# A change to a kernel

A Trainium2 kernel in raw Bass. Each change is traced through the code before it is run; then its result is given, and at the end why.

## The inputs

The reference program's inputs, by name, type and shape:

~~~text
x: float32 [64, 2048, 24, 12]
L0_conv_pe_w: float32 [2048, 768]
L0_conv_pe_b: float32 [768]
L0_conv_ln_g: float32 [768]
L0_conv_ln_b: float32 [768]
L0_conv_in_w: float32 [768, 3072]
L0_conv_conv_w: float32 [1536, 1, 3]
L0_conv_conv_b: float32 [1536]
L0_conv_A_log: float32 [1536, 16]
L0_conv_xproj_w: float32 [1536, 80]
L0_conv_dtproj_w: float32 [48, 1536]
L0_conv_dtproj_b: float32 [1536]
L0_conv_D_param: float32 [1536]
L0_conv_out_w: float32 [1536, 2048]
L1_conv_pe_w: float32 [2048, 768]
L1_conv_pe_b: float32 [768]
L1_conv_ln_g: float32 [768]
L1_conv_ln_b: float32 [768]
L1_conv_in_w: float32 [768, 3072]
L1_conv_conv_w: float32 [1536, 1, 3]
L1_conv_conv_b: float32 [1536]
L1_conv_A_log: float32 [1536, 16]
L1_conv_xproj_w: float32 [1536, 80]
L1_conv_dtproj_w: float32 [48, 1536]
L1_conv_dtproj_b: float32 [1536]
L1_conv_D_param: float32 [1536]
L1_conv_out_w: float32 [1536, 2048]
L2_conv_pe_w: float32 [2048, 768]
L2_conv_pe_b: float32 [768]
L2_conv_ln_g: float32 [768]
L2_conv_ln_b: float32 [768]
L2_conv_in_w: float32 [768, 3072]
L2_conv_conv_w: float32 [1536, 1, 3]
L2_conv_conv_b: float32 [1536]
L2_conv_A_log: float32 [1536, 16]
L2_conv_xproj_w: float32 [1536, 80]
L2_conv_dtproj_w: float32 [48, 1536]
L2_conv_dtproj_b: float32 [1536]
L2_conv_D_param: float32 [1536]
L2_conv_out_w: float32 [1536, 2048]
L3_conv_pe_W: float32 [2048, 768]
L3_conv_pe_b: float32 [768]
L3_conv_ln_g: float32 [768]
L3_conv_ln_b: float32 [768]
L3_conv_in_W: float32 [768, 3072]
L3_conv_conv_w: float32 [1536, 1, 3]
L3_conv_conv_b: float32 [1536]
L3_conv_xproj_W: float32 [1536, 80]
L3_conv_dt_W: float32 [48, 1536]
L3_conv_dt_b: float32 [1536]
L3_conv_A_log: float32 [1536, 16]
L3_conv_D_param: float32 [1536]
L3_conv_out_W: float32 [1536, 2048]
~~~

## The kernel

This version passes the check below. Parts that the changes do not touch are left out, as marked.

~~~python
from contextlib import ExitStack
import numpy as np
import concourse.bass as bass
from concourse import mybir
ALU = mybir.AluOpType
ACT = mybir.ActivationFunctionType
AX = mybir.AxisListType
F32 = mybir.dt.float32
BF16 = mybir.dt.bfloat16
P = 128
LAYERS = 4
B, C, H, W = 64, 2048, 24, 12
PIX = H * W
G3 = 3
T = G3 * G3
HID, INNER, STATE, RANK = 768, 1536, 16, 48
EPS = 1e-5
GN_GROUPS = 32
CJ = C // P
KH = HID // P
KI = INNER // P
DBC = RANK + 2 * STATE
HALVES = 2
HB = B // HALVES
TOK = HB * T
QB = 4
QG = B // QB
HG = HB // QB
CHUNKS = 4
JC = CJ // CHUNKS
CHUNK = JC * TOK
PACK = JC * QB * T
NQ = 4
NS = STATE // NQ
NDA, NST = 2, 3
STEPS = KI * NQ
MT = 4
XB = QB
FREE = 1
V_PEB, V_G, V_B = 0, KH, 2 * KH
V_CW = 3 * KH
V_CB = V_CW + 3 * KI
V_DTB = V_CB + KI
V_D = V_DTB + KI
V_A = V_D + KI
NV = V_A + KI * STATE
C_ID, C_BLK, C_ONE = 0, P, 2 * P
C_RS, C_PS, C_LE, C_EN, C_IE = (3 * P + T * n for n in range(5))
NC = 3 * P + 5 * T
# ... lines 50 to 63 left out
    py = np.kron(np.eye(G3), np.ones((1, H // G3))) / (H // G3)
# ... lines 65 to 85 left out
BACK_STEP = [1 + j * 19 // 16 for j in range(CJ)]
CHUNK_STEP = [BACK_STEP[c * JC + JC - 1] for c in range(CHUNKS)]
SUM_STEP = [n + 2 for n in CHUNK_STEP]
GN_STEP = SUM_STEP[-1] + 1
VEC_STEP = GN_STEP
PE_STEP = [GN_STEP + 2 + m * 10 // 6 for m in range(KH)]
LN_STEP = PE_STEP[-1] + 1
IN_STEP = [LN_STEP + 4 + i * 8 // 12 for i in range(KI)]
TANH_STEP = IN_STEP[-1] + 1
XP_STEP = TANH_STEP + 1
DT_STEP = [[XP_STEP + 1, 4, 10][m // MT] for m in range(KI)]
Z_STEP = [2 * NQ * (m // 2) + m % 2 for m in range(KI)]
assert DT_STEP[0] < STEPS
def on(n, steps):
    return [i for i, at in enumerate(steps) if at == n]
class Plan:
    def __init__(self, back, here, front):
        self.steps = []
        for n in range(STEPS):
            todo = []
            if back:
                todo += [("out", j) for j in on(n, BACK_STEP)]
            if here:
                todo += [("dt", m) for m in on(n, DT_STEP) if m >= MT]
            if front:
                todo += [("pe", m) for m in on(n, PE_STEP)]
                todo += [("in", i) for i in on(n, IN_STEP)]
                todo += [("xp", i) for i in range(2) if n == XP_STEP]
                todo += [("dt", m) for m in on(n, DT_STEP) if m < MT]
            if here:
                todo += [("z", m) for m in on(n, Z_STEP)]
            self.steps.append(todo)
        every = [e for todo in self.steps for e in todo]
        self.product = {e: i for i, e in enumerate(e for e in every if e[0] in ("out", "dt", "pe", "in"))}
        self.chunks = [e for e in every if e[0] in ("out", "pe", "xp") or (e[0] in ("in", "z") and e[1] % 2 == 0)]
        self.chunk = {e: i for i, e in enumerate(self.chunks)}
        assert len(self.product) % 2 == 0 and len(self.chunks) % 2 == 0
        self.pairs = len(self.product) // 2, len(self.chunks) // 2
FIRST, SLOT_0, MIDDLE, SLOT_LAST, ENDING = (Plan(*which) for which in (
    (False, False, True), (False, True, True), (True, True, True), (True, True, False), (True, False, False)))
class Order:
    def __init__(self, eng, sem):
        self.eng, self.sem, self.base, self.k = eng, sem, 0, 0
    def done(self, ins):
        ins.then_inc(self.sem, 1)
        self.k += 1
    def wait(self):
        self.eng.wait_ge(self.sem, self.base + self.k)
    def link(self, ins):
        self.done(ins)
        self.wait()
    def loop(self, start, end, per):
        return _OrderLoop(self, start, end, per)
class _OrderLoop:
    def __init__(self, order, start, end, per):
        self.o, self.start, self.end, self.per = order, start, end, per
    def __enter__(self):
# ... lines 143 to 177 left out
FUNCTIONALS = 20
# ... lines 179 to 215 left out
    esum = sb("esum", [P, QB], F32)
# ... lines 217 to 232 left out
        def _(sp):
            sp.dma_start(con[:], con_d).then_inc(con_full, 16)
            def load(image, i):
                sp.dma_start(xb[:, i, :], xv[bass.ds(image, 1)].rearrange("o p n -> (o p) n")).then_inc(x_full[i], 16)
            for i in range(XB):
                load(i, i)
            with sp.Fori(0, QG - 1) as g:
                for i in range(XB):
                    sp.wait_ge(x_summed, g * QB + i + 1)
                    sp.wait_ge(x_squared, FREE + (g * QB + i + 1) * 2)
                    load((g + 1) * QB + i, i)
        @block.gpsimd
        def _(pool):
            pool.sem_inc(stage_free, FREE)
            pool.wait_ge(zero_set, 1)
            for h in range(HALVES):
                for c in range(CHUNKS):
                    pool.dma_start(s_d[h, c], zero[:]).then_inc(zero_stored, 16)
            with pool.Fori(0, QG) as g:
                pool.wait_ge(staged, g + 1)
                pool.sem_inc(pool_steps, 1)
                pool.dma_start(pr_d[bass.ds(g, 1)].rearrange("o p a n -> (o p) (a n)"),
                               stage[:].rearrange("p a j b k -> p (a j b k)")).then_inc(stored, 16)
                pool.wait_ge(stored, (g + 1) * 16)
                pool.sem_inc(stage_free, 1)
            pool.wait_ge(zero_stored, 16 * HALVES * CHUNKS)
            pool.wait_ge(stored, 16 * QG)
        @block.scalar
        def _(act):
            half = CJ * PIX // 2
            act.sem_inc(x_squared, FREE)
            with act.Fori(0, QG) as g:
                for i in range(QB):
                    act.wait_ge(x_full[i], (g + 1) * 16)
                    for n in range(2):
                        act.wait_ge(x_squared, FREE + (g * QB + i) * 2 + n)
                        act.activation(junk[:, 0:half], xb[:, i, n * half:(n + 1) * half], ACT.Square,
                                       accum_out=sumsq[:, bass.ds(g * QB + i, 1), n:n + 1]).then_inc(x_squared, 1)
                act.wait_ge(staged, g + 1)
                act.activation(sq_r[:], stage[:, 0].rearrange("p j b k -> p (j b k)"), ACT.Square).then_inc(r_squared, 1)
# ... lines 273 to 332 left out
def layers(nc, sb, ps, sem, con_d, vec_d, pe_d, in_d, xp_d, dt_d, out_d, pr_d, s_d, bc_d, cperp):
# ... lines 334 to 343 left out
    hid = sb("hid", [P, 2, KH * TOK], F32)
    zs = sb("zs", [P, 2, TOK], F32)
    zt = sb("zt", [P, 2, TOK], F32)
# ... lines 347 to 356 left out
    ldr = [ld[:, (2 + k) * CHUNK:(3 + k) * CHUNK] for k in range(2)]
    tok = ld[:, 0:KH * TOK]
    tok2 = ld[:, 2 * CHUNK:2 * CHUNK + KH * TOK]
    mm_ps = ps("mm_ps", [P, 2, 512], F32)
    y_ps = ps("y_ps", [P, 2, 512], F32)
    gm_ps = ps("gm_ps", [P, 512], F32)
    ge_ps = ps("ge_ps", [P, 512], F32)
    ln_ps = ps("ln_ps", [P, 512], F32)
    z_ps = ps("z_ps", [P, 512], F32)
    xp_ps = ln_ps
    con_full = sem("con_full")
    vec_full = sem("vec_full")
# ... lines 369 to 372 left out
    bc_stored = sem("bc_stored")
    bc_full = [sem(f"bc_full{q}") for q in range(NQ)]
    mm_done = sem("mm_done")
    mm_free = [sem(f"mm_free{i}") for i in range(2)]
    p_sum, r_sum, r_sq = sem("p_sum"), sem("r_sum"), sem("r_sq")
    ge_done = sem("ge_done")
    gn_var, gn_std = sem("gn_var"), sem("gn_std")
# ... lines 380 to 382 left out
    tok_centred, tok_sq, tok_normed = sem("tok_centred"), sem("tok_sq"), sem("tok_normed")
    h_ready = sem("h_ready")
    xs_mid, conv_tanh, u_ready = sem("xs_mid"), sem("conv_tanh"), sem("u_ready")
    z_done, z_tanh, z_free = sem("z_done"), sem("z_tanh"), sem("z_free")
    xp_done, dbc_ready = sem("xp_done"), sem("dbc_ready")
    dtw_full = sem("dtw_full")
    sp_ready, delta_ready = sem("sp_ready"), sem("delta_ready")
# ... lines 390 to 399 left out
    LAST = LAYERS * HALVES - 1
    GROUPS = KI // MT
    def chunk4(buf):
        return buf.rearrange("p (g j n) -> p g j n", j=JC, n=QB * T)
    class Slot:
        def __init__(self, plan, s, l, h, pairs, back, here, front):
            self.plan, self.s, self.l, self.h = plan, s, l, h
            self.products, self.chunks = pairs
            self.back, self.here, self.front = back, here, front
        def made(self, *e):
            return 2 * self.products + self.plan.product[e] + 1
        def bank(self, *e):
            n = self.plan.product[e]
            return n % 2, self.products + n // 2
        def used(self, *e):
            n = self.plan.product[e]
            return self.products + (n + 2) // 2, self.products + (n + 1) // 2
        def weights(self, *e):
            n = self.plan.chunk[e]
            return n % 2, self.chunks + n // 2 + 1
    def each_slot(run, loop):
        def after(*plans):
            return tuple(sum(p.pairs[i] for p in plans) for i in range(2))
        def middle(s):
            return tuple(a + (s - 1) * b for a, b in zip(after(FIRST, SLOT_0), MIDDLE.pairs))
        run(Slot(FIRST, -1, None, 1, (0, 0), None, None, 0))
        run(Slot(SLOT_0, 0, 0, 0, after(FIRST), None, 0, 0))
        with loop(0, LAYERS - 1) as l:
            run(Slot(MIDDLE, l * 2 + 1, l, 1, middle(l * 2 + 1), l, l, l + 1))
            run(Slot(MIDDLE, l * 2 + 2, l + 1, 0, middle(l * 2 + 2), l, l + 1, l + 1))
        run(Slot(SLOT_LAST, LAST, LAYERS - 1, 1, middle(LAST), LAYERS - 1, LAYERS - 1, None))
        run(Slot(ENDING, LAST + 1, None, 0, tuple(a + b for a, b in zip(middle(LAST), SLOT_LAST.pairs)), LAYERS - 1, None, None))
    def row(w, l, chunk):
        w = w[l] if isinstance(l, int) else w[bass.ds(l, 1)].rearrange("a c p n -> (a c) p n")
        return w[chunk]
    with nc.Block() as block:
        @block.sync
        def _(sp):
            def finished(t, e):
                kind, i = e
                if kind == "xp":
                    return xp_done, 2 * (t.s + 1) + i + 1
                if kind == "z":
                    return z_done, t.s * KI + i + 2
                return mm_done, t.made(kind, i + (kind == "in"))
            def run(t):
                plan = t.plan
                for n, e in enumerate(plan.chunks):
                    kind, i = e
                    if e == ("xp", 0):
                        if t.here is not None:
                            sp.wait_ge(mm_done, t.made("dt", KI - 1))
                        sp.dma_start(dtw[:], row(dt_d, t.front, 0)).then_inc(dtw_full, 16)
                    if n >= 2:
                        sp.wait_ge(*finished(t, plan.chunks[n - 2]))
                    elif plan is ENDING:
                        sp.wait_ge(z_done, LAST * KI + KI - 2 * (1 - n))
                    elif plan is not FIRST:
                        sp.wait_ge(xp_done, 2 * t.s + n + 1)
                    w_d, l, c = {"out": (out_d, t.back, i), "pe": (pe_d, t.front, i), "in": (in_d, t.front, i // 2),
                                 "xp": (xp_d, t.front, i), "z": (in_d, t.here, KI // 2 + i // 2)}[kind]
                    src = row(w_d, l, c)
                    sp.dma_start(wring[:, n % 2, 0:src.shape[1]], src).then_inc(w_full[n % 2], 16)
            each_slot(run, sp.Fori)
        @block.gpsimd
        def _(pool):
            pool.dma_start(con[:], con_d).then_inc(con_full, 16)
            def move(dst, src):
                pool.sem_inc(pool_steps, 1)
                return pool.dma_start(dst, src)
            def load_s(h, c):
                move(lds[:, c % 2, :], s_d[h, c]).then_inc(s_full[c % 2], 16)
            def load_pr(h, c):
                for a, buf in ((1, ldp[c % 2]), (0, ldr[c % 2])):
                    move(buf.rearrange("p (g n) -> p g n", n=PACK),
                         pr_d[h * HG:(h + 1) * HG, :, a, c * PACK:(c + 1) * PACK].rearrange("g p n -> p g n")
                         ).then_inc(pr_full[c % 2], 16)
            def state(t, s, h):
                front = t.front is not None
                if front:
                    if t.back is not None:
                        pool.wait_ge(yhat_ready, FREE + s - 1)
                    src = vec_d[t.front] if isinstance(t.front, int) else vec_d[bass.ds(t.front, 1)].rearrange("a p n -> (a p) n")
                    move(vec[:, h, :], src).then_inc(vec_full, 16)
                load_s(h, 0)
                load_s(h, 1)
                if front:
                    if t.here is not None:
                        pool.wait_ge(h_ready, s)
                    load_pr(h, 0)
                    load_pr(h, 1)
                for c in range(CHUNKS):
                    if t.back is not None:
                        for k, uses in enumerate(t.used("out", c * JC + JC - 1)):
                            pool.wait_ge(mm_free[k], FREE + uses)
                        move(s_d[h, c], lds[:, c % 2, :]).then_inc(s_stored[c % 2], 16)
                        pool.wait_ge(s_stored[c % 2], ((s - 2) * 2 + c // 2 + 1) * 16)
                    if front:
                        pool.wait_ge(r_sum, s * CHUNKS + c + 1)
                        pool.wait_ge(ge_done, s * CHUNKS + c + 1)
                    if c + 2 < CHUNKS:
                        load_s(h, c + 2)
                        if front:
                            load_pr(h, c + 2)
            def spread(s, h):
                pool.wait_ge(dbc_ready, s + 1)
                move(bc_d[h], dbc[RANK:DBC, :]).then_inc(bc_stored, 16)
                pool.wait_ge(bc_stored, (s + 1) * 16)
                for q in range(NQ):
                    if not isinstance(s, int) or s > 0:
                        pool.wait_ge(sc_ready, s * STEPS - NQ + q + 1)
                    for a in range(2):
                        r = slice(a * STATE + q * NS, a * STATE + (q + 1) * NS)
                        move(bc[:, r, :], bc_d[h, r, :].unsqueeze(0).broadcast_to([P, NS, TOK])).then_inc(bc_full[q], 16)
            def run(t):
                state(t, t.s + 1, 1 - t.h)
                if t.front is not None:
                    spread(t.s + 1, 1 - t.h)
            each_slot(run, pool.Fori)
        @block.tensor
        def _(pe):
# ... lines 521 to 526 left out
            def product(t, e, ksteps, lhs, rhs):
                k, uses = t.bank(*e)
                pe.wait_ge(mm_free[k], FREE + uses)
                for n in range(ksteps):
                    ins = pe.matmul(mm_ps[:, k, 0:TOK], lhs(n), rhs(n), start=(n == 0), stop=(n == ksteps - 1))
                ins.then_inc(mm_done, 1)
            def weights(t, *e):
                k, uses = t.weights(*e)
                pe.wait_ge(w_full[k], uses * 16)
                return wring[:, k, :]
            def project(t, e):
# ... lines 538 to 567 left out
                    product(t, e, 1, lambda n: dtw[:, i * P:(i + 1) * P], lambda n: dbc[0:RANK, :])
                if kind == "z":
                    w = weights(t, kind, i - i % 2)[:, i % 2 * KH * P:]
                    pe.wait_ge(z_free, FREE + s * KI + i)
                    for n in range(KH):
                        ins = pe.matmul(z_ps[:, 0:TOK], w[:, n * P:(n + 1) * P], hid[:, h, n * TOK:(n + 1) * TOK],
                                        start=(n == 0), stop=(n == KH - 1))
                    ins.then_inc(z_done, 1)
            def norm_sums(s, h, n):
                for c in on(n, SUM_STEP):
                    pe.wait_ge(p_sum, s * CHUNKS + c + 1)
                    pv = xy[:, h, c * CHUNK:(c + 1) * CHUNK].rearrange("p (g j b k) -> p g j b k", j=JC, b=QB, k=T)
                    for j in range(JC):
                        pe.matmul(gm_ps[:, 0:HB], blk, pv[:, :, j, :, 0], start=(c == 0 and j == 0),
                                  stop=(c == CHUNKS - 1 and j == JC - 1))
                    pe.wait_ge(r_sq, s * CHUNKS + c + 1)
                    rv = chunk4(ldr[c % 2])
                    for j in range(JC):
                        ins = pe.matmul(ge_ps[:, 0:TOK], blk, rv[:, :, j, :], start=(c == 0 and j == 0),
                                        stop=(c == CHUNKS - 1 and j == JC - 1))
                    ins.then_inc(ge_done, 1)
                for when, src, there in ((LN_STEP + 1, tok, tok_biased), (LN_STEP + 2, tok2, tok_sq)):
                    if n == when:
                        pe.wait_ge(there, s + 1)
                        for m in range(KH):
                            ins = pe.matmul(ln_ps[:, 0:TOK], one, src[:, m * TOK:(m + 1) * TOK], start=(m == 0),
                                            stop=(m == KH - 1))
                        ins.then_inc(ln_sum, 1)
            def state_sum(s, n):
                m, q = n // NQ, n % NQ
                if q == 0:
                    pe.wait_ge(y_free[m % 2], FREE + s * (KI // 2) + m // 2)
                pe.wait_ge(sc_ready, s * STEPS + n + 1)
                for t in range(NS // 2):
                    ins = pe.matmul(y_ps[:, m % 2, 0:TOK], ident, st[:, n % NST, t * TOK:(t + 1) * TOK],
                                    start=(q == 0 and t == 0), stop=(q == NQ - 1 and t == NS // 2 - 1))
                ins.then_inc(sc_used[n % NST], 1)
            def run(t):
                for n in range(STEPS):
                    if t.front is not None:
                        norm_sums(t.s + 1, 1 - t.h, n)
                    for e in t.plan.steps[n]:
                        project(t, e)
                    if t.here is not None:
                        state_sum(t.s, n)
            each_slot(run, pe.Fori)
        @block.scalar
        def _(act):
            o = Order(act, own_a)
            def step_sizes(t, s, h, g):
                if g == 0:
                    act.wait_ge(u_ready, s + 1)
                for m in range(g * MT, (g + 1) * MT):
                    k = t.bank("dt", m)[0]
                    act.wait_ge(mm_done, t.made("dt", m))
                    act.activation(xy[:, h, m * TOK:(m + 1) * TOK], mm_ps[:, k, 0:TOK], ACT.Identity,
                                   bias=vec[:, h, V_DTB + m:V_DTB + m + 1]).then_inc(mm_free[k], 1)
                for k, uses in enumerate(t.used("dt", (g + 1) * MT - 1)):
                    act.wait_ge(mm_free[k], FREE + uses)
                act.wait_ge(delta_ready, FREE + s * GROUPS + g)
                o.link(act.activation(softp[:], xy[:, h, g * MT * TOK:(g + 1) * MT * TOK], ACT.Abs))
                o.link(act.activation(softp[:], softp[:], ACT.Exp, scale=-1.0))
                act.activation(softp[:], softp[:], ACT.Ln, bias=1.0).then_inc(sp_ready, 1)
            def front_step(t, s, h, n):
                if n == VEC_STEP:
                    act.wait_ge(vec_full, (s + 1) * 16)
                    o.done(act.activation(half_cw[:], vec[:, h, V_CW:V_CW + 4 * KI], ACT.Copy, scale=0.5))
                    o.link(act.activation(neg_a[:, h, :], vec[:, h, V_A:V_A + KI * STATE], ACT.Exp))
                    o.link(act.activation(neg_a[:, h, :], neg_a[:, h, :], ACT.Copy, scale=-1.0))
                for c in on(n, CHUNK_STEP):
                    act.wait_ge(r_sum, s * CHUNKS + c + 1)
                    act.activation(ldr[c % 2], ldr[c % 2], ACT.Square).then_inc(r_sq, 1)
                if n == GN_STEP:
                    act.wait_ge(gn_var, s + 1)
                    act.activation(small[:, 3, :], small[:, 3, :], ACT.Sqrt).then_inc(gn_std, 1)
                if n == LN_STEP:
                    act.wait_ge(tok_points, s + 1)
                    for m in range(KH):
                        v = tok[:, m * TOK:(m + 1) * TOK]
                        ins = act.activation(v, v, ACT.Identity, bias=vec[:, h, V_PEB + m:V_PEB + m + 1])
                    ins.then_inc(tok_biased, 1)
                if n == LN_STEP + 1:
                    act.wait_ge(tok_centred, s + 1)
                    act.activation(tok2, tok, ACT.Square).then_inc(tok_sq, 1)
                if n == LN_STEP + 2:
                    act.wait_ge(ln_sum, 2 * s + 2)
                    act.activation(rexp[:], ln_ps[:, 0:TOK], ACT.Sqrt, bias=EPS).then_inc(ln_std, 1)
                    act.wait_ge(tok_normed, s + 1)
                    for m in range(KH):
                        v = slice(m * TOK, (m + 1) * TOK)
                        ins = act.activation(hid[:, h, v], tok[:, v], ACT.Identity, scale=vec[:, h, V_G + m:V_G + m + 1],
                                             bias=vec[:, h, V_B + m:V_B + m + 1])
                    ins.then_inc(h_ready, 1)
                for i in on(n, IN_STEP):
                    act.wait_ge(mm_done, t.made("in", i))
                    act.activation(us[:, h, i * TOK:(i + 1) * TOK], mm_ps[:, t.bank("in", i)[0], 0:TOK], ACT.Identity,
                                   scale=half_cw[:, i * 3 + 1:i * 3 + 2],
                                   bias=half_cw[:, i + 3 * KI:i + 3 * KI + 1]).then_inc(xs_mid, 1)
                if n == TANH_STEP:
                    for k, uses in enumerate(t.used("in", KI - 1)):
                        act.wait_ge(mm_free[k], FREE + uses)
                    act.activation(xy[:, h, 0:KI * TOK], us[:, h, :], ACT.Tanh).then_inc(conv_tanh, 1)
                if n == XP_STEP:
                    act.wait_ge(xp_done, 2 * s + 2)
                    act.activation(dbc[:], xp_ps[0:DBC, 0:TOK], ACT.Copy).then_inc(dbc_ready, 1)
                if n == DT_STEP[0]:
                    step_sizes(t, s, h, 0)
            def factors(s, h, n, func, bias):
# ... lines 676 to 678 left out
                if n % (MT * NQ) == 0:
                    act.wait_ge(delta_ready, FREE + s * GROUPS + n // (MT * NQ) + 1)
                act.wait_ge(dA_free[n % NDA], FREE + s * (STEPS // NDA) + n // NDA)
                d = xy[:, h, m * TOK:(m + 1) * TOK].rearrange("p (b t) -> p b t", t=T)[:, :, 1:T]
                for t in range(NS):
# ... lines 684 to 697 left out
            def run(t):
                here = t.here is not None
                if here:
                    ahead(t.s, t.l, t.h, 0)
                for n in range(STEPS):
                    if here and n + 1 < STEPS:
                        ahead(t.s, t.l, t.h, n + 1)
                    if here:
                        for m in on(n, Z_STEP):
                            act.wait_ge(z_done, t.s * KI + m + 1)
                            act.activation(zt[:, m % 2, :], z_ps[:, 0:TOK], ACT.Tanh, scale=0.5).then_inc(z_tanh, 1)
                        for g in range(1, GROUPS):
                            if n == DT_STEP[g * MT]:
                                step_sizes(t, t.s, t.h, g)
                    if t.front is not None:
                        front_step(t, t.s + 1, 1 - t.h, n)
            each_slot(run, lambda a, b: o.loop(a, b, HALVES * (3 + 2 * GROUPS)))
        @block.vector
        def _(dve):
            o = Order(dve, own_d)
            for k in range(2):
                dve.sem_inc(mm_free[k], FREE)
                dve.sem_inc(y_free[k], FREE)
            dve.sem_inc(yhat_ready, FREE)
            dve.sem_inc(z_free, FREE)
            dve.sem_inc(delta_ready, FREE)
            for q in range(NDA):
                dve.sem_inc(dA_free[q], FREE)
# ... lines 726 to 733 left out
            def read_out(t, *e):
                for k, uses in enumerate(t.used(*e)):
                    dve.wait_ge(mm_free[k], FREE + uses)
            def back_step(t, s, h, n):
                for j in on(n, BACK_STEP):
                    c, k = j // JC, t.bank("out", j)[0]
                    if j % JC == 0:
                        dve.wait_ge(s_full[c % 2], ((s + 2) * (CHUNKS // 2) + c // 2 + 1) * 16)
                    dve.wait_ge(mm_done, t.made("out", j))
                    v = chunk4(lds[:, c % 2, :])[:, :, j % JC, :]
                    dve.tensor_tensor(v, v, mm_ps[:, k, 0:TOK].rearrange("p (g n) -> p g n", g=HG), ALU.add
                                      ).then_inc(mm_free[k], 1)
            def step_sizes(s, h, g):
                dve.wait_ge(sp_ready, s * GROUPS + g + 1)
                v = xy[:, h, g * MT * TOK:(g + 1) * MT * TOK]
                dve.scalar_tensor_tensor(v, v, 0.0, softp[:], ALU.max, ALU.add).then_inc(delta_ready, 1)
            def front_step(t, s, h, n):
# ... lines 751 to 758 left out
                    dve.tensor_tensor(ldr[k], ldr[k], lds[:, k, :], ALU.add).then_inc(r_sum, 1)
                if n == GN_STEP:
                    dve.wait_ge(ge_done, (s + 1) * CHUNKS)
                    o.done(dve.tensor_scalar(mean, gm_ps[:, 0:HB], 1.0 / (C // GN_GROUPS), None, ALU.mult))
                    o.done(dve.tensor_reduce(esum, ge_ps[:, 0:TOK].rearrange("p (b k) -> p b k", k=T), AX.X, ALU.add))
                    o.wait()
                    o.done(dve.tensor_tensor(esum, esum, cgrp[:, h * HB:(h + 1) * HB], ALU.add))
                    o.done(dve.tensor_tensor(mm2, mean, mean, ALU.mult))
                    o.wait()
                    o.link(dve.scalar_tensor_tensor(var, mm2, -float(C // GN_GROUPS), esum, ALU.mult, ALU.add))
                    dve.tensor_scalar(var, var, 1.0 / (C // GN_GROUPS * PIX), EPS, ALU.mult, ALU.add).then_inc(gn_var, 1)
                    for c in range(CHUNKS):
                        v = xy[:, h, c * CHUNK:(c + 1) * CHUNK].rearrange("p (g j b k) -> p g j b k", j=JC, b=QB, k=T)[:, :, :, :, 0]
# ... lines 772 to 782 left out
                for m in on(n, PE_STEP):
                    k = t.bank("pe", m)[0]
                    dve.wait_ge(mm_done, t.made("pe", m))
                    dve.tensor_tensor(images(tok[:, m * TOK:(m + 1) * TOK]), images(mm_ps[:, k, 0:TOK]), le,
                                      ALU.mult).then_inc(mm_free[k], 1)
                tk = tok.rearrange("p (m n) -> p m n", n=TOK)
                def over_m(v):
# ... lines 790 to 808 left out
                for i in on(n, IN_STEP):
# ... lines 810 to 814 left out
                    dve.scalar_tensor_tensor(uv[:, :, 0:T - 1], pv[:, :, 1:T], half_cw[:, i * 3 + 2:i * 3 + 3],
                                             uv[:, :, 0:T - 1], ALU.mult, ALU.add).then_inc(mm_free[k], 1)
                if n == TANH_STEP:
                    dve.wait_ge(conv_tanh, s + 1)
# ... lines 819 to 823 left out
            def recurrence(s, h, n):
# ... lines 825 to 829 left out
                if n % (MT * NQ) == 0:
                    dve.wait_ge(delta_ready, FREE + s * GROUPS + n // (MT * NQ) + 1)
                if m == 0:
                    dve.wait_ge(bc_full[q], (s + 1) * 32)
# ... lines 834 to 836 left out
                v = buf.rearrange("p (n t) -> p n t", t=TOK)
                dve.wait_ge(sc_used[n % NST], FREE + s * (STEPS // NST) + n // NST)
                o.link(dve.tensor_tensor(v, bc[:, q * NS:(q + 1) * NS, :],
                                         wt[:].unsqueeze(1).broadcast_to([P, NS, TOK]), ALU.mult))
                dve.wait_ge(dA_ready, s * STEPS + n + 1)
                dve.tensor_tensor_scan(buf, dA[:, n % NDA, :], buf, 0.0, ALU.mult, ALU.add).then_inc(dA_free[n % NDA], 1)
                dve.wait_ge(dA_free[n % NDA], FREE + s * (STEPS // NDA) + n // NDA + 1)
                o.link(dve.tensor_tensor(v, v, bc[:, STATE + q * NS:STATE + (q + 1) * NS, :], ALU.mult))
                dve.tensor_tensor(v[:, 0:NS // 2], v[:, 0:NS // 2], v[:, NS // 2:NS], ALU.add).then_inc(sc_ready, 1)
            def gated(s, h, m):
                tile = slice(m * TOK, (m + 1) * TOK)
                u = us[:, h, :]
                last = m * NQ + NQ - 1
                dve.wait_ge(sc_used[last % NST], FREE + s * (STEPS // NST) + last // NST + 1)
                dve.scalar_tensor_tensor(u[:, tile], u[:, tile], vec[:, h, V_D + m:V_D + m + 1], y_ps[:, m % 2, 0:TOK],
                                         ALU.mult, ALU.add).then_inc(y_free[m % 2], 1)
                dve.wait_ge(y_free[m % 2], FREE + s * (KI // 2) + m // 2 + 1)
                dve.wait_ge(z_free, FREE + s * KI + m + 1)
                o.link(dve.scalar_tensor_tensor(u[:, tile], u[:, tile], 0.5, zs[:, m % 2, :], ALU.mult, ALU.mult))
                if m % MT == MT - 1:
                    some = slice((m + 1 - MT) * TOK, (m + 1) * TOK)
                    uv, tmp = u[:, some], xy[:, h, some]
                    to_modes(dve, o, along_x(uv, MT * HB), along_x(tmp, MT * HB))
                    to_modes(dve, o, along_y(tmp, MT * HB), along_y(uv, MT * HB))
                    if m == KI - 1:
                        dve.tensor_tensor(images(uv), images(uv), en, ALU.mult).then_inc(yhat_ready, 1)
                    else:
                        o.done(dve.tensor_tensor(images(uv), images(uv), en, ALU.mult))
            def run(t):
                s, h = t.s, t.h
                for n in range(STEPS):
                    if t.here is not None:
                        recurrence(s, h, n)
                        if n % NQ == 1 and n > NQ:
                            gated(s, h, n // NQ - 1)
                        for m in on(n, Z_STEP):
                            dve.wait_ge(z_tanh, s * KI + m + 1)
                            dve.scalar_tensor_tensor(zs[:, m % 2, :], zt[:, m % 2, :], 1.0, z_ps[:, 0:TOK],
                                                     ALU.add, ALU.mult).then_inc(z_free, 1)
                        for g in range(1, GROUPS):
                            if n == DT_STEP[g * MT] + 1:
                                step_sizes(s, h, g)
                    if t.back is not None:
                        back_step(t, s - 1, 1 - h, n)
                    if t.front is not None:
                        front_step(t, s + 1, 1 - h, n)
                if t.here is not None:
                    gated(s, h, KI - 1)
            per = 5 + 4 + 2 + 7 + 2 + KI + KI + 2 * STEPS + KI + 9 * (KI // MT) - 1
            each_slot(run, lambda a, b: o.loop(a, b, HALVES * per))
def apply(nc, sb, ps, sem, x, con_d, spread_d, s_d, out):
    PB = 2 * QB
    RT = PB * T
    AB = 4
# ... lines 891 to 913 left out
    GROUPS = B // PB
    QUADS = PB * CHUNKS + 2
    def image(v, b):
        return v[bass.ds(b, 1)].rearrange("o p n -> (o p) n")
    with nc.Block() as block:
        @block.sync
        def _(sp):
            for i in range(AB):
                sp.dma_start(xa[:, i].rearrange("p j n -> p (j n)"), image(xv, i)).then_inc(x_full[i], 16)
            with sp.Fori(0, B // AB - 1) as n:
                for i in range(AB):
                    sp.wait_ge(x_stored[i], (n + 1) * 16)
                    sp.dma_start(xa[:, i].rearrange("p j n -> p (j n)"), image(xv, (n + 1) * AB + i)).then_inc(x_full[i], 16)
        @block.gpsimd
        def _(pool):
            pool.dma_start(con[:], con_d).then_inc(con_full, 16)
            pool.dma_start(spread[:].rearrange("p b n -> p (b n)"), spread_d).then_inc(con_full, 16)
            def fetch(h, g, k):
                for gg in range(2):
                    src = s_d[h:h + 1].rearrange("o c p (g n) -> (o p) c g n", g=HG)[:, :, g * 2 + gg, :]
                    pool.dma_start(modes[:, k, :].rearrange("p (c g n) -> p c g n", c=CHUNKS, g=2)[:, :, gg, :],
                                   src).then_inc(s_full[k], 16)
            for g in range(GROUPS):
                if g >= 2:
                    pool.wait_ge(points_ready, g - 1)
                fetch(g // (GROUPS // HALVES), g % (GROUPS // HALVES), g % 2)
        @block.scalar
        def _(act):
            def store(b, i, uses):
                act.wait_ge(acc_read, uses)
                act.dma_start(image(ov, b), xa[:, i].rearrange("p j n -> p (j n)")).then_inc(x_stored[i], 16)
            with act.Fori(0, GROUPS) as g:
                for e in range(2):
                    act.wait_ge(acc_read, 2 * FREE + g * QUADS + e + 1)
                    act.wait_ge(resized, FREE + g * PB * CHUNKS)
                    act.activation(part[:, 0, e * (C // 2):(e + 1) * (C // 2)], turned[:, e, :], ACT.Copy).then_inc(high_ready, 1)
                for i in range(PB):
                    store(g * PB + i, i % AB, 2 * FREE + g * QUADS + 2 + (i + 1) * CHUNKS)
            for i in range(AB):
                act.wait_ge(x_stored[i], B // AB * 16)
        @block.tensor
        def _(pe):
            pe.sem_inc(resized, FREE)
            pe.wait_ge(con_full, 32)
            pe.wait_ge(spread_ready, 1)
            with pe.Fori(0, GROUPS) as g:
                pe.wait_ge(points_ready, g + 1)
                pv = points[:].rearrange("p (j n) -> p j n", j=CJ)
                for e in range(2):
                    pe.wait_ge(acc_read, 2 * FREE + g * QUADS + e - 1)
                    for j in range(CJ // 2):
                        jj = e * (CJ // 2) + j
                        dst = acc[0:RT, e].rearrange("p a n -> p (a n)")[:, j * P:(j + 1) * P]
                        ins = pe.matmul(dst, pv[:, jj, :], con[:, C_ID:C_ID + P], start=True, stop=True)
                    ins.then_inc(turned_ps, 1)
                pe.wait_ge(low_ready, g + 1)
                for i in range(PB):
                    for c in range(CHUNKS):
                        pe.wait_ge(acc_read, 2 * FREE + g * QUADS + 2 + i * CHUNKS + c - 1)
                        for j in range(JC):
                            for n in range(3):
                                ins = pe.matmul(acc[:, c % 2, j, 0:PIX], part[:, n, (c * JC + j) * P:(c * JC + j + 1) * P],
                                                spreadb[:, i, :], start=(n == 0), stop=(n == 2))
                        ins.then_inc(resized, 1)
        @block.vector
        def _(dve):
            o = Order(dve, own)
            dve.sem_inc(acc_read, 2 * FREE)
            dve.wait_ge(con_full, 32)
            dve.tensor_copy(spreadb[:], spread[:]).then_inc(spread_ready, 1)
            ie = con[:, C_IE:C_IE + T].unsqueeze(1).broadcast_to([P, CJ * PB, T])
            def group(g, k, uses):
                dve.wait_ge(s_full[k], uses * 32)
                m = modes[:, k, :]
                v = m.rearrange("p (r t) -> p r t", t=T)
                o.link(dve.tensor_tensor(v, v, ie, ALU.mult))
                to_points(dve, o, along_x(m, CJ * PB), along_x(points, CJ * PB))
                yi, yo = along_y(points, CJ * PB), along_y(m, CJ * PB)
                to_points(dve, o, yi, yo)
                pv = points[:].rearrange("p (c j g n) -> p c g j n", c=CHUNKS, j=JC, g=2)
                mv = m.rearrange("p (c g j n) -> p c g j n", c=CHUNKS, g=2, j=JC)
                for c in range(CHUNKS):
                    ins = dve.tensor_copy(pv[:, c], mv[:, c])
                ins.then_inc(points_ready, 1)
                for e in range(2):
                    dve.wait_ge(turned_ps, g * 2 + e + 1)
                    dve.tensor_scalar(turned[:, e, :], acc[0:RT, e].rearrange("p a n -> p (a n)")[:, 0:C // 2],
                                      1.0, None, ALU.mult).then_inc(acc_read, 1)
                    dve.wait_ge(acc_read, 2 * FREE + g * QUADS + e + 1)
                    dve.wait_ge(high_ready, g * 2 + e + 1)
                    cols = slice(e * (C // 2), (e + 1) * (C // 2))
                    o.link(dve.tensor_tensor(turned[:, e, :], turned[:, e, :], part[:, 0, cols], ALU.subtract))
                    o.link(dve.tensor_scalar(part[:, 1, cols], turned[:, e, :], 1.0, None, ALU.mult))
                    ins = dve.tensor_tensor(part[:, 2, cols], turned[:, e, :], part[:, 1, cols], ALU.subtract)
                ins.then_inc(low_ready, 1)
                for i in range(PB):
                    dve.wait_ge(x_full[i % AB], (g * (PB // AB) + i // AB + 1) * 16)
                    for c in range(CHUNKS):
                        dve.wait_ge(resized, FREE + (g * PB + i) * CHUNKS + c + 1)
                        v = xa[:, i % AB, c * JC:(c + 1) * JC, :]
                        dve.tensor_tensor(v, v, acc[:, c % 2, :, 0:PIX], ALU.add).then_inc(acc_read, 1)
            with o.loop(0, GROUPS // 2, 2 * (1 + 8 + 4)) as i:
                for k in range(2):
                    group(i * 2 + k, k, i + 1)
def program(nc, t, out):
    ctx = ExitStack()
    with ctx:
        cperp = ctx.enter_context(nc.sbuf_tensor("cperp", [P, B], F32))
        pr_d = nc.dram_tensor("pr_scratch", (QG, P, 2, CJ * QB * T), F32, kind="Internal").ap()
        s_d = nc.dram_tensor("s_scratch", (HALVES, CHUNKS, P, CHUNK), F32, kind="Internal").ap()
        bc_d = nc.dram_tensor("bc_scratch", (HALVES, 2 * STATE, TOK), F32, kind="Internal").ap()
        def phase(build, *args):
            with ExitStack() as own:
                build(nc, lambda n, shape, dt: own.enter_context(nc.sbuf_tensor(n, shape, dt)),
                      lambda n, shape, dt: own.enter_context(nc.psum_tensor(n, shape, dt)),
                      lambda n: ctx.enter_context(nc.semaphore(n)), *args)
# ... lines 1030 to 1032 left out
def kernel(**inputs):
# ... lines 1034 to 1057 left out
    t = {n: nc.dram_tensor(f"{n}_dram", a.shape, mybir.dt.from_np(a.dtype), kind="ExternalInput").ap() for n, a in arrays.items()}
    out = nc.dram_tensor("out_dram", (B, C, H, W), F32, kind="ExternalOutput").ap()
# ... lines 1060 to 1063 left out
~~~

## The check

Each version is built for the chip and then run in the instruction-level simulator with its race detector on. The run must end, and the outputs must be finite and agree with the reference within bounds. A version can fail by a data race, a semaphore race, a deadlock, NaN or inf, wrong values, a read of memory that it has not written, or a refusal by the build. The simulator fills memory that was never written with NaN and refuses most reads of bytes that still belong to an earlier tile.

## Change 1, to the kernel above

~~~diff
--- before.py
+++ after.py
@@ -34,6 +34,7 @@
 NS = STATE // NQ
 NDA, NST = 2, 3
 STEPS = KI * NQ
+MB = 4
 MT = 4
 XB = QB
 FREE = 1
@@ -94,7 +95,7 @@
 TANH_STEP = IN_STEP[-1] + 1
 XP_STEP = TANH_STEP + 1
 DT_STEP = [[XP_STEP + 1, 4, 10][m // MT] for m in range(KI)]
-Z_STEP = [2 * NQ * (m // 2) + m % 2 for m in range(KI)]
+Z_STEP = [2 * NQ * (m // 2) + 2 for m in range(KI)]
 assert DT_STEP[0] < STEPS
 def on(n, steps):
     return [i for i, at in enumerate(steps) if at == n]
@@ -116,13 +117,14 @@
                 todo += [("z", m) for m in on(n, Z_STEP)]
             self.steps.append(todo)
         every = [e for todo in self.steps for e in todo]
-        self.product = {e: i for i, e in enumerate(e for e in every if e[0] in ("out", "dt", "pe", "in"))}
+        self.product = {e: i for i, e in enumerate(e for e in every if e[0] != "xp")}
         self.chunks = [e for e in every if e[0] in ("out", "pe", "xp") or (e[0] in ("in", "z") and e[1] % 2 == 0)]
         self.chunk = {e: i for i, e in enumerate(self.chunks)}
-        assert len(self.product) % 2 == 0 and len(self.chunks) % 2 == 0
-        self.pairs = len(self.product) // 2, len(self.chunks) // 2
+        assert len(self.chunks) % 2 == 0
 FIRST, SLOT_0, MIDDLE, SLOT_LAST, ENDING = (Plan(*which) for which in (
     (False, False, True), (False, True, True), (True, True, True), (True, True, False), (True, False, False)))
+ROUND = 2 * len(MIDDLE.product), 2 * len(MIDDLE.chunks)
+assert ROUND[0] % MB == 0
 class Order:
     def __init__(self, eng, sem):
         self.eng, self.sem, self.base, self.k = eng, sem, 0, 0
@@ -357,12 +359,11 @@
     ldr = [ld[:, (2 + k) * CHUNK:(3 + k) * CHUNK] for k in range(2)]
     tok = ld[:, 0:KH * TOK]
     tok2 = ld[:, 2 * CHUNK:2 * CHUNK + KH * TOK]
-    mm_ps = ps("mm_ps", [P, 2, 512], F32)
+    mm_ps = ps("mm_ps", [P, MB, 512], F32)
     y_ps = ps("y_ps", [P, 2, 512], F32)
-    gm_ps = ps("gm_ps", [P, 512], F32)
-    ge_ps = ps("ge_ps", [P, 512], F32)
+    gm_ps = ps("gm_ps", [P, 512], F32)[:, 0:HB]
     ln_ps = ps("ln_ps", [P, 512], F32)
-    z_ps = ps("z_ps", [P, 512], F32)
+    ge_ps = ln_ps[:, 0:TOK]
     xp_ps = ln_ps
     con_full = sem("con_full")
     vec_full = sem("vec_full")
@@ -373,7 +374,7 @@
     bc_stored = sem("bc_stored")
     bc_full = [sem(f"bc_full{q}") for q in range(NQ)]
     mm_done = sem("mm_done")
-    mm_free = [sem(f"mm_free{i}") for i in range(2)]
+    mm_free = [sem(f"mm_free{i}") for i in range(MB)]
     p_sum, r_sum, r_sq = sem("p_sum"), sem("r_sum"), sem("r_sq")
     ge_done = sem("ge_done")
     gn_var, gn_std = sem("gn_var"), sem("gn_std")
@@ -383,7 +384,7 @@
     tok_centred, tok_sq, tok_normed = sem("tok_centred"), sem("tok_sq"), sem("tok_normed")
     h_ready = sem("h_ready")
     xs_mid, conv_tanh, u_ready = sem("xs_mid"), sem("conv_tanh"), sem("u_ready")
-    z_done, z_tanh, z_free = sem("z_done"), sem("z_tanh"), sem("z_free")
+    z_tanh = sem("z_tanh")
     xp_done, dbc_ready = sem("xp_done"), sem("dbc_ready")
     dtw_full = sem("dtw_full")
     sp_ready, delta_ready = sem("sp_ready"), sem("delta_ready")
@@ -402,33 +403,33 @@
     def chunk4(buf):
         return buf.rearrange("p (g j n) -> p g j n", j=JC, n=QB * T)
     class Slot:
-        def __init__(self, plan, s, l, h, pairs, back, here, front):
+        def __init__(self, plan, s, l, h, before, rounds, back, here, front):
             self.plan, self.s, self.l, self.h = plan, s, l, h
-            self.products, self.chunks = pairs
+            self.products, self.chunks = before[0], before[1] // 2 + rounds * ROUND[1] // 2
+            self.rounds, self.uses = rounds * ROUND[0], rounds * (ROUND[0] // MB)
             self.back, self.here, self.front = back, here, front
         def made(self, *e):
-            return 2 * self.products + self.plan.product[e] + 1
+            return self.rounds + self.products + self.plan.product[e] + 1
         def bank(self, *e):
-            n = self.plan.product[e]
-            return n % 2, self.products + n // 2
+            n = self.products + self.plan.product[e]
+            return n % MB, self.uses + n // MB
         def used(self, *e):
-            n = self.plan.product[e]
-            return self.products + (n + 2) // 2, self.products + (n + 1) // 2
+            n = self.products + self.plan.product[e]
+            return [self.uses + (n + MB - k) // MB for k in range(MB)]
         def weights(self, *e):
             n = self.plan.chunk[e]
             return n % 2, self.chunks + n // 2 + 1
     def each_slot(run, loop):
         def after(*plans):
-            return tuple(sum(p.pairs[i] for p in plans) for i in range(2))
-        def middle(s):
-            return tuple(a + (s - 1) * b for a, b in zip(after(FIRST, SLOT_0), MIDDLE.pairs))
-        run(Slot(FIRST, -1, None, 1, (0, 0), None, None, 0))
-        run(Slot(SLOT_0, 0, 0, 0, after(FIRST), None, 0, 0))
+            return sum(len(p.product) for p in plans), sum(len(p.chunks) for p in plans)
+        start = (FIRST, SLOT_0)
+        run(Slot(FIRST, -1, None, 1, (0, 0), 0, None, None, 0))
+        run(Slot(SLOT_0, 0, 0, 0, after(FIRST), 0, None, 0, 0))
         with loop(0, LAYERS - 1) as l:
-            run(Slot(MIDDLE, l * 2 + 1, l, 1, middle(l * 2 + 1), l, l, l + 1))
-            run(Slot(MIDDLE, l * 2 + 2, l + 1, 0, middle(l * 2 + 2), l, l + 1, l + 1))
-        run(Slot(SLOT_LAST, LAST, LAYERS - 1, 1, middle(LAST), LAYERS - 1, LAYERS - 1, None))
-        run(Slot(ENDING, LAST + 1, None, 0, tuple(a + b for a, b in zip(middle(LAST), SLOT_LAST.pairs)), LAYERS - 1, None, None))
+            run(Slot(MIDDLE, l * 2 + 1, l, 1, after(*start), l, l, l, l + 1))
+            run(Slot(MIDDLE, l * 2 + 2, l + 1, 0, after(*start, MIDDLE), l, l, l + 1, l + 1))
+        run(Slot(SLOT_LAST, LAST, LAYERS - 1, 1, after(*start), LAYERS - 1, LAYERS - 1, LAYERS - 1, None))
+        run(Slot(ENDING, LAST + 1, None, 0, after(*start, SLOT_LAST), LAYERS - 1, LAYERS - 1, None, None))
     def row(w, l, chunk):
         w = w[l] if isinstance(l, int) else w[bass.ds(l, 1)].rearrange("a c p n -> (a c) p n")
         return w[chunk]
@@ -439,9 +440,7 @@
                 kind, i = e
                 if kind == "xp":
                     return xp_done, 2 * (t.s + 1) + i + 1
-                if kind == "z":
-                    return z_done, t.s * KI + i + 2
-                return mm_done, t.made(kind, i + (kind == "in"))
+                return mm_done, t.made(kind, i + (kind in ("in", "z")))
             def run(t):
                 plan = t.plan
                 for n, e in enumerate(plan.chunks):
@@ -453,7 +452,7 @@
                     if n >= 2:
                         sp.wait_ge(*finished(t, plan.chunks[n - 2]))
                     elif plan is ENDING:
-                        sp.wait_ge(z_done, LAST * KI + KI - 2 * (1 - n))
+                        sp.wait_ge(mm_done, t.products + t.rounds - 2 * (1 - n))
                     elif plan is not FIRST:
                         sp.wait_ge(xp_done, 2 * t.s + n + 1)
                     w_d, l, c = {"out": (out_d, t.back, i), "pe": (pe_d, t.front, i), "in": (in_d, t.front, i // 2),
@@ -568,22 +567,18 @@
                     product(t, e, 1, lambda n: dtw[:, i * P:(i + 1) * P], lambda n: dbc[0:RANK, :])
                 if kind == "z":
                     w = weights(t, kind, i - i % 2)[:, i % 2 * KH * P:]
-                    pe.wait_ge(z_free, FREE + s * KI + i)
-                    for n in range(KH):
-                        ins = pe.matmul(z_ps[:, 0:TOK], w[:, n * P:(n + 1) * P], hid[:, h, n * TOK:(n + 1) * TOK],
-                                        start=(n == 0), stop=(n == KH - 1))
-                    ins.then_inc(z_done, 1)
+                    product(t, e, KH, lambda n: w[:, n * P:(n + 1) * P], lambda n: hid[:, h, n * TOK:(n + 1) * TOK])
             def norm_sums(s, h, n):
                 for c in on(n, SUM_STEP):
                     pe.wait_ge(p_sum, s * CHUNKS + c + 1)
                     pv = xy[:, h, c * CHUNK:(c + 1) * CHUNK].rearrange("p (g j b k) -> p g j b k", j=JC, b=QB, k=T)
                     for j in range(JC):
-                        pe.matmul(gm_ps[:, 0:HB], blk, pv[:, :, j, :, 0], start=(c == 0 and j == 0),
+                        pe.matmul(gm_ps, blk, pv[:, :, j, :, 0], start=(c == 0 and j == 0),
                                   stop=(c == CHUNKS - 1 and j == JC - 1))
                     pe.wait_ge(r_sq, s * CHUNKS + c + 1)
                     rv = chunk4(ldr[c % 2])
                     for j in range(JC):
-                        ins = pe.matmul(ge_ps[:, 0:TOK], blk, rv[:, :, j, :], start=(c == 0 and j == 0),
+                        ins = pe.matmul(ge_ps, blk, rv[:, :, j, :], start=(c == 0 and j == 0),
                                         stop=(c == CHUNKS - 1 and j == JC - 1))
                     ins.then_inc(ge_done, 1)
                 for when, src, there in ((LN_STEP + 1, tok, tok_biased), (LN_STEP + 2, tok2, tok_sq)):
@@ -608,8 +603,10 @@
                         norm_sums(t.s + 1, 1 - t.h, n)
                     for e in t.plan.steps[n]:
                         project(t, e)
-                    if t.here is not None:
-                        state_sum(t.s, n)
+                    if t.here is not None and n > 0:
+                        state_sum(t.s, n - 1)
+                if t.here is not None:
+                    state_sum(t.s, STEPS - 1)
             each_slot(run, pe.Fori)
         @block.scalar
         def _(act):
@@ -704,8 +701,8 @@
                         ahead(t.s, t.l, t.h, n + 1)
                     if here:
                         for m in on(n, Z_STEP):
-                            act.wait_ge(z_done, t.s * KI + m + 1)
-                            act.activation(zt[:, m % 2, :], z_ps[:, 0:TOK], ACT.Tanh, scale=0.5).then_inc(z_tanh, 1)
+                            act.wait_ge(mm_done, t.made("z", m))
+                            act.activation(zt[:, m % 2, :], mm_ps[:, t.bank("z", m)[0], 0:TOK], ACT.Tanh, scale=0.5).then_inc(z_tanh, 1)
                         for g in range(1, GROUPS):
                             if n == DT_STEP[g * MT]:
                                 step_sizes(t, t.s, t.h, g)
@@ -715,11 +712,11 @@
         @block.vector
         def _(dve):
             o = Order(dve, own_d)
+            for k in range(MB):
+                dve.sem_inc(mm_free[k], FREE)
             for k in range(2):
-                dve.sem_inc(mm_free[k], FREE)
                 dve.sem_inc(y_free[k], FREE)
             dve.sem_inc(yhat_ready, FREE)
-            dve.sem_inc(z_free, FREE)
             dve.sem_inc(delta_ready, FREE)
             for q in range(NDA):
                 dve.sem_inc(dA_free[q], FREE)
@@ -759,8 +756,8 @@
                     dve.tensor_tensor(ldr[k], ldr[k], lds[:, k, :], ALU.add).then_inc(r_sum, 1)
                 if n == GN_STEP:
                     dve.wait_ge(ge_done, (s + 1) * CHUNKS)
-                    o.done(dve.tensor_scalar(mean, gm_ps[:, 0:HB], 1.0 / (C // GN_GROUPS), None, ALU.mult))
-                    o.done(dve.tensor_reduce(esum, ge_ps[:, 0:TOK].rearrange("p (b k) -> p b k", k=T), AX.X, ALU.add))
+                    o.done(dve.tensor_scalar(mean, gm_ps, 1.0 / (C // GN_GROUPS), None, ALU.mult))
+                    o.done(dve.tensor_reduce(esum, ge_ps.rearrange("p (b k) -> p b k", k=T), AX.X, ALU.add))
                     o.wait()
                     o.done(dve.tensor_tensor(esum, esum, cgrp[:, h * HB:(h + 1) * HB], ALU.add))
                     o.done(dve.tensor_tensor(mm2, mean, mean, ALU.mult))
@@ -843,7 +840,7 @@
                 dve.wait_ge(dA_free[n % NDA], FREE + s * (STEPS // NDA) + n // NDA + 1)
                 o.link(dve.tensor_tensor(v, v, bc[:, STATE + q * NS:STATE + (q + 1) * NS, :], ALU.mult))
                 dve.tensor_tensor(v[:, 0:NS // 2], v[:, 0:NS // 2], v[:, NS // 2:NS], ALU.add).then_inc(sc_ready, 1)
-            def gated(s, h, m):
+            def gated(t, s, h, m):
                 tile = slice(m * TOK, (m + 1) * TOK)
                 u = us[:, h, :]
                 last = m * NQ + NQ - 1
@@ -851,7 +848,8 @@
                 dve.scalar_tensor_tensor(u[:, tile], u[:, tile], vec[:, h, V_D + m:V_D + m + 1], y_ps[:, m % 2, 0:TOK],
                                          ALU.mult, ALU.add).then_inc(y_free[m % 2], 1)
                 dve.wait_ge(y_free[m % 2], FREE + s * (KI // 2) + m // 2 + 1)
-                dve.wait_ge(z_free, FREE + s * KI + m + 1)
+                k, uses = t.bank("z", m)
+                dve.wait_ge(mm_free[k], FREE + uses + 1)
                 o.link(dve.scalar_tensor_tensor(u[:, tile], u[:, tile], 0.5, zs[:, m % 2, :], ALU.mult, ALU.mult))
                 if m % MT == MT - 1:
                     some = slice((m + 1 - MT) * TOK, (m + 1) * TOK)
@@ -868,11 +866,12 @@
                     if t.here is not None:
                         recurrence(s, h, n)
                         if n % NQ == 1 and n > NQ:
-                            gated(s, h, n // NQ - 1)
+                            gated(t, s, h, n // NQ - 1)
                         for m in on(n, Z_STEP):
                             dve.wait_ge(z_tanh, s * KI + m + 1)
-                            dve.scalar_tensor_tensor(zs[:, m % 2, :], zt[:, m % 2, :], 1.0, z_ps[:, 0:TOK],
-                                                     ALU.add, ALU.mult).then_inc(z_free, 1)
+                            k = t.bank("z", m)[0]
+                            dve.scalar_tensor_tensor(zs[:, m % 2, :], zt[:, m % 2, :], 1.0, mm_ps[:, k, 0:TOK],
+                                                     ALU.add, ALU.mult).then_inc(mm_free[k], 1)
                         for g in range(1, GROUPS):
                             if n == DT_STEP[g * MT] + 1:
                                 step_sizes(s, h, g)
@@ -881,7 +880,7 @@
                     if t.front is not None:
                         front_step(t, s + 1, 1 - h, n)
                 if t.here is not None:
-                    gated(s, h, KI - 1)
+                    gated(t, s, h, KI - 1)
             per = 5 + 4 + 2 + 7 + 2 + KI + KI + 2 * STEPS + KI + 9 * (KI // MT) - 1
             each_slot(run, lambda a, b: o.loop(a, b, HALVES * per))
 def apply(nc, sb, ps, sem, x, con_d, spread_d, s_d, out):
~~~

### Trace

1. The diff, hunk by hunk.
- `MB = 4` is new.
- `Z_STEP` becomes `2 * NQ * (m // 2) + 2`, so both z tiles of a pair share a step.
- `self.product` also counts "z"; the evenness assert on products and `pairs` go; `ROUND` is added with `assert ROUND[0] % MB == 0`.
- `mm_ps` grows to four banks, `z_ps` goes, `gm_ps` is sliced, and `ge_ps` becomes a view of `ln_ps`.
- `mm_free` has four semaphores; `z_done` and `z_free` go.
- `Slot` computes `made`, `bank`, `used` and `weights` from a static prefix plus rounds. `each_slot` passes both.
- Sync: `finished` and the ENDING wait use `mm_done`.
- PE: z goes through `product`; GroupNorm sums use the new views; `state_sum` lags one step.
- ACT: the z Tanh waits on `mm_done` and reads `mm_ps`.
- DVE: `MB` initial increments, z release on `mm_free[k]`, and `gated` takes `t`.

2. Schedule numbers. `BACK_STEP` is 1,2,3,4,5,6,8,9,10,11,12,14,15,16,17,18. `CHUNK_STEP` is 4,9,14,18 and `SUM_STEP` is 6,11,16,20. `GN_STEP` is 21, `PE_STEP` is 23,24,26,28,29,31 and `LN_STEP` is 32. `IN_STEP` runs 36 to 43, `TANH_STEP` is 44, `XP_STEP` is 45. `DT_STEP` is 46 for m 0-3, 4 for m 4-7, 10 for m 8-11. New `Z_STEP` is 2,2,10,10,18,18,26,26,34,34,42,42. The old one was 0,1,8,9,16,17 and so on, so z never met step 10 before.

3. Do the counts hold? Products: FIRST 6+12+4 = 22. SLOT_0 is 8+6+12+4+12 = 42. MIDDLE is 16+12+6+12+12 = 58, so `ROUND[0]` = 116, and 116 % 4 = 0. SLOT_LAST is 16+8+12 = 36. Chunks are 14, 20, 36, 22 and 16, all even. The first MIDDLE starts at 64 and the second at 122. Since `bank` adds `self.products` before `n % MB`, the odd start 122 % 4 = 2 is handled. ENDING starts at 100 plus three rounds, which matches the order of the calls. `used` for n=0 gives [1,0,0,0], correct.

4. PSUM space: 4 + 2 + 1 + 1 = 8 banks of 2 KiB, and the Trainium skill's PSUM page gives eight per partition. It fits exactly.

5. Does `ge_ps` over `ln_ps` lose a sum? GroupNorm sums end at step 20. DVE reads at 21, followed by `o.wait()` before it computes variance. The LN matmuls are at 33 and 34, behind `tok_biased`, which needs ACT's `tok_points` wait. The increment of `tok_points` is in a left-out part of DVE's `front_step`. The pe products that precede it are read by DVE after the GN step, so the order appears sound. `gm_ps` has its own bank, so its open group does not clear the ge group's bits.

6. `self.chunks` uses `rounds * ROUND[1] // 2`. In the loop, `rounds` is the loop value, so a floor division falls on an expression. No printed line shows whether expressions take it; no finding rests on this.

7. `state_sum` lag: recurrence(n) waits for the use of slot n-3, done by PE in step n-2. `gated` for m=0 runs at n=5 and needs `state_sum(3)`, done in PE step 4. PE step 4 needs DVE only through recurrence(3) and earlier bank releases. That closes.

8. Now the z and dt products in SLOT_0, where `back` is false. The step lists put dt (m >= 4) ahead of z. Local product indices:
- step 2: z0=0, z1=1
- step 4: dt4..dt7 = 2..5
- step 10: dt8=6, dt9=7, dt10=8, dt11=9, z2=10, z3=11

Adding `self.products` = 22 gives dt8=28, dt9=29, dt10=30, dt11=31, z2=32. Banks: dt8 has 28 % 4 = 0 and z2 has 32 % 4 = 0.

9. PE at step 10. For z2, `bank` returns (0, 8), so `pe.wait_ge(mm_free[k], FREE + uses)` asks `mm_free[0]` for 9. Bank 0 is used earlier by indices 0,4,8,12,16,20,24,28, which is eight uses. With the initial FREE of 1, the value 9 exists only after all eight are released, dt8 (index 28) included.

10. Who releases dt8? Only ACT's `step_sizes`: `act.activation(xy..., mm_ps[:, k, 0:TOK], ...).then_inc(mm_free[k], 1)`. For g=2 it is called under `if n == DT_STEP[g * MT]`, that is n = 10.

11. What stands before it on ACT? In `run`, at n = 10, `for m in on(n, Z_STEP)` comes first, with m=2: `act.wait_ge(mm_done, t.made("z", m))`. `made` is 22+10+1 = 33. `mm_done` gets one increment per product, all from PE in order, and the 33rd is z2 itself. Before z2 it stands at 32.

12. Could something break this? ACT is a strict FIFO by the Trainium skill's PSUM page, and its wait stands in its own instruction stream, so step_sizes(2) cannot pass it. PE must issue z2's matmul after its wait on `mm_free[0]`. DVE's releases on bank 0 cover z, pe, in and out products only; index 28 is not one of these. `ahead` is partly left out, but it comes before the z wait for this step and prints no release. Thus PE holds z2 for dt8's release, and ACT holds dt8's release for z2. DVE then stops at `z_tanh` for m=2.

13. The earlier pair is no obstacle: z0 and z1 are indices 22 and 23, needing 18 and 19 (FIRST's in products) released by DVE in FIRST. dt4..dt7 at 24..27 need 20..23; 22 and 23 are released by DVE at step 2 once Tanh is done. Execution therefore reaches step 10.

14. MIDDLE repeats the cycle: dt8 = 15 and z2 = 19 locally, again four apart. It would be met in every slot with `here` set.

15. Earlier races? Tanh and DVE read the same z bank, but DVE waits `z_tanh` first. `zs` and `zt` have one slot per parity: in DVE order z2 follows `gated(0)` at n=5 and `gated(1)` at n=9, whose `o.link` waits cover their reads of `zs`, and ACT's z2 Tanh follows DVE's read of `zt` for z0 through `mm_done` and PE's wait for z0's bank. Nothing printed races before step 10 of SLOT_0.

16. Weighing: the wait cycle at step 10 of SLOT_0 holds on every schedule, since four dt products fill all four banks ahead of z2 while ACT takes z2 first. The floor division is only an unknown of the builder. The forecast is a deadlock between PE and ACT.

Verdict before the run: it deadlocks (chance of passing: 3 in 100).

### Result

The version deadlocked.

~~~text
DeadlockException: Deadlock detected!
simulate(): machine quiescent with 38 timeline(s) still parked — deadlock:
  core 0 I-1190: parked on SemWait { wait: SyncWait { sync_type: semaphore, id: 138, ant_name: Some("ge_done"), wait_mode: sem_ge_imm, wait_value: Some(6), wait_reg: None }, receive_overhead_ns: 8 }
  core 0 I-1945: parked on SemWait { wait: SyncWait { sync_type: semaphore, id: 131, ant_name: Some("mm_free0"), wait_mode: sem_ge_imm, wait_value: Some(9), wait_reg: None }, receive_overhead_ns: 29 }
  core 0 I-506: parked on SemWait { wait: SyncWait { sync_type: semaphore, id: 130, ant_name: Some("mm_done"), wait_mode: sem_ge_imm, wait_value: Some(34), wait_reg: None }, receive_overhead_ns: 0 }
  core 0 I-5346: parked on SemWait { wait: SyncWait { sync_type: semaphore, id: 130, ant_name: Some("mm_done"), wait_mode: sem_ge_imm, wait_value: Some(33), wait_reg: None }, receive_overhead_ns: 8 }
[cut]
~~~

## Trying a fix

Steps 8 to 12 found it: I-1945, waiting for `mm_free0` at 9, is PE before z2. I-5346, waiting for `mm_done` at 33, is ACT's z2 Tanh. `Plan` must list z ahead of dt and out, as ACT and DVE take it.

~~~diff
--- before.py
+++ after.py
@@ -104,5 +104,5 @@
         self.steps = []
         for n in range(STEPS):
-            todo = []
+            todo = [("z", m) for m in on(n, Z_STEP)] if here else []
             if back:
                 todo += [("out", j) for j in on(n, BACK_STEP)]
@@ -114,6 +114,4 @@
                 todo += [("xp", i) for i in range(2) if n == XP_STEP]
                 todo += [("dt", m) for m in on(n, DT_STEP) if m < MT]
-            if here:
-                todo += [("z", m) for m in on(n, Z_STEP)]
             self.steps.append(todo)
         every = [e for todo in self.steps for e in todo]
~~~

PE then issues z2 and z3 before dt8, matching ACT. It also closes a hidden MIDDLE cycle: dt11 needs out8's bank, which DVE releases only after z2. Reordering only ACT would leave that one. Counts, banks and chunks follow the `Plan` order, and SLOT_LAST still ends on z8 and z10. The risk is an ordering in left-out `project` or `front_step` lines, or a race beyond SLOT_0 that the deadlock hid. Chance of passing: 87 in 100.

The patched version passed the check.

The run confirms the cure in the check; the patched version was not run on a chip. "`Plan` must list z ahead of dt and out" claims too much: z between out8 and dt8 would also free both cycles by the code, since z2 and z3 take neither bank. At steps such as 18, out15 now queues behind z on PE, so some freedom is given up.

## Why change 1 failed

The rule comes from the code: a consumer must not wait for a claim before it has freed the bank that this claim, or one before it in the producer's order, takes again. Before the change z had its own `z_ps` and `z_free`, and `Z_STEP` never fell on 10. A chip would hang too (not run): the Trainium skill's debugging page lists unsatisfiable semaphore waits as a cause of hangs.

The trace in hindsight. The trace's forecast was right, by the right cause; steps 8 to 12 decided it.

Step 13 is false in "18 and 19 (FIRST's in products) released by DVE". FIRST has pe at 0..5, in at 6..17 and dt at 18..21, so 18 and 19 are dt0 and dt1, released by ACT. The conclusion stands, since execution reached step 10.

Step 14 is false in "It would be met in every slot with `here` set". Its indices 15 and 19 are right, but PE would stop earlier, at dt11 (18 locally), whose bank out8 (14) holds. DVE releases out8 in `back_step` at step 10, behind its `z_tanh` wait for z2. By the code MIDDLE would deadlock as well, but through DVE; the failing run never got there.

The doubt of step 6 about floor division is settled: the version was built and simulated, and the patched version keeps that line. Step 5 rested on left-out `front_step` lines, and step 12 assumed that `ahead` releases no bank; the patched version keeps both.

To carry over. When a product joins a shared ring of PSUM banks, list each step's claims in PE order. Check that no consumer engine waits, directly or through another engine, for a later claim before it releases one that lies a full ring or more earlier: in `MIDDLE`, out8 is five claims ahead of z2.
